# Rework of how the first-pass mask-up stack tile (`a_tile`) is masked, differenced and split into high and low parts on the Vector engine

A Trainium2 kernel in raw Bass, reviewed for correctness before it was run.

## The reference

~~~python
import numpy as np
import jax
import jax.numpy as jnp
def _softmax(x, axis=-1):
    return jax.nn.softmax(x, axis=axis)
def _gelu(x):
    return jax.nn.gelu(x, approximate=True)
def _silu(x):
    return jax.nn.silu(x)
def _sigmoid(x):
    return jax.nn.sigmoid(x)
def _layernorm(x, axis=-1, eps=1e-05):
    m = jnp.mean(x, axis=axis, keepdims=True)
    v = jnp.var(x, axis=axis, keepdims=True)
    return (x - m) / jnp.sqrt(v + eps)
def _scatter_add(tgt, idx, src, axis=0):
    return tgt.at[idx].add(src)
def _segment_sum(src, seg, n):
    return jax.ops.segment_sum(src, seg, n)
kernel_name = 'mk_flamingo_gated_d1_seqx_r4_7e32c1'
def setup_inputs(seed: int=0):
    np.random.seed(seed)
    _w = jnp.asarray
    def _rec_inputs():
        import jax
        import jax.numpy as jnp
        _rk = jax.random.key(seed)
        x = -0.0005207 + 1.001 * jax.random.normal(jax.random.fold_in(_rk, 1), (8, 256, 512), jnp.float32)
        _lenS = 256 - jax.random.randint(jax.random.fold_in(_rk, 7), (8,), 0, max(1, 256 // 4) + 1, jnp.int32)
        _lenS2 = 256 - jax.random.randint(jax.random.fold_in(_rk, 8), (8,), 0, max(1, 256 // 4) + 1, jnp.int32)
        _ctx_2048P = jax.random.normal(jax.random.fold_in(_rk, 12), (8, 16, 512), jnp.float32)
        _ctx_2048c = jax.random.dirichlet(jax.random.fold_in(_rk, 512), 0.3 * jnp.ones((16,), jnp.float32), (8, 256))
        _ctx_2048t = jnp.einsum('bsk,bkd->bsd', _ctx_2048c, _ctx_2048P)
        _ctx_2048t = _ctx_2048t * jax.lax.rsqrt(jnp.mean(jnp.square(_ctx_2048t)) + 1e-12) * 0.953939
        ctx_2048 = -5.72187e-05 + 0.999849 * (_ctx_2048t + 0.3 * jax.random.normal(jax.random.fold_in(_rk, 612), (8, 256, 512), jnp.float32))
        _validS = jnp.arange(256)[None, :] < _lenS[:, None]
        _validS2 = jnp.arange(256)[None, :] < _lenS2[:, None]
        _causal = jnp.tril(jnp.ones((256, 256), dtype=bool))
        mask_BxSx4224_bf0 = jnp.logical_not(jnp.ones((8, 256, 1056), dtype=bool))
        _g = jax.random.normal(jax.random.fold_in(_rk, 9001), (2, 1), jnp.float32)
        _g = jnp.sign(_g) * jnp.maximum(jnp.abs(_g), 1.0) + (_g == 0) * 1.0
        g_xattn = _g[0]
        g_ffn = _g[1]
        return (x, ctx_2048, mask_BxSx4224_bf0, g_xattn, g_ffn)
    x, ctx_2048, mask_BxSx4224_bf0, g_xattn, g_ffn = _rec_inputs()
    def _L0_xattn_setup():
        import jax, jax.numpy as jnp
        import numpy as np
        import math
        DIM = 512
        B, Q_LEN, KV_LEN = (8, 128, 1024)
        key = jax.random.key(seed)
        ks = jax.random.split(key, 8)
        x = jax.random.normal(ks[0], (B, Q_LEN, DIM), dtype=jnp.float32)
        mask = jnp.zeros((B, Q_LEN, KV_LEN + Q_LEN), dtype=bool)
        k_cache = jax.random.normal(ks[1], (B, KV_LEN, DIM), dtype=jnp.float32)
        v_cache = jax.random.normal(ks[2], (B, KV_LEN, DIM), dtype=jnp.float32)
        scale = 1.0 / math.sqrt(DIM)
        wq = jax.random.normal(ks[3], (DIM, DIM), dtype=jnp.float32) * scale
        wk = jax.random.normal(ks[4], (DIM, DIM), dtype=jnp.float32) * scale
        wv = jax.random.normal(ks[5], (DIM, DIM), dtype=jnp.float32) * scale
        wo = jax.random.normal(ks[6], (DIM, DIM), dtype=jnp.float32) * scale
        return {'x': x, 'mask': mask, 'k_cache': k_cache, 'v_cache': v_cache, 'wq': wq, 'wk': wk, 'wv': wv, 'wo': wo}
    _L0_xattn_all = _L0_xattn_setup()
    _L0_xattn_in = {k: v for k, v in _L0_xattn_all.items() if k in ('wq', 'wk', 'wv', 'wo')}
    del _L0_xattn_all
    def _L0_ffn_setup():
        import jax, jax.numpy as jnp
        import numpy as np
        TOP_K = 8
        NEG_INF = -1000000000.0
        key = jax.random.key(seed)
        ks = jax.random.split(key, 6)
        B, S, H, I, E, G, GS = (1, 512, 512, 352, 64, 8, 8)
        sc = 0.02
        return {'hidden_states': jax.random.normal(ks[0], (B, S, H), jnp.float32), 'gate_w': jax.random.normal(ks[1], (E, H), jnp.float32) * sc, 'mask_up_w': jax.random.normal(ks[2], (G, H, GS), jnp.float32) * sc, 'gate_proj_w': jax.random.normal(ks[3], (G, I, H), jnp.float32) * sc, 'up_proj_w': jax.random.normal(ks[4], (G, I, H), jnp.float32) * sc, 'down_proj_w': jax.random.normal(ks[5], (G, H, I), jnp.float32) * sc, 'inv_map': jnp.arange(G * GS, dtype=jnp.int64).reshape(G, GS)}
    _L0_ffn_all = _L0_ffn_setup()
    _L0_ffn_in = {k: v for k, v in _L0_ffn_all.items() if k in ('gate_w', 'mask_up_w', 'gate_proj_w', 'up_proj_w', 'down_proj_w', 'inv_map')}
    del _L0_ffn_all
    return {'x': x, 'ctx_2048': ctx_2048, 'mask_BxSx4224_bf0': mask_BxSx4224_bf0, 'g_xattn': g_xattn, 'g_ffn': g_ffn, 'L0_xattn_wq': _L0_xattn_in['wq'], 'L0_xattn_wk': _L0_xattn_in['wk'], 'L0_xattn_wv': _L0_xattn_in['wv'], 'L0_xattn_wo': _L0_xattn_in['wo'], 'L0_ffn_gate_w': _L0_ffn_in['gate_w'], 'L0_ffn_mask_up_w': _L0_ffn_in['mask_up_w'], 'L0_ffn_gate_proj_w': _L0_ffn_in['gate_proj_w'], 'L0_ffn_up_proj_w': _L0_ffn_in['up_proj_w'], 'L0_ffn_down_proj_w': _L0_ffn_in['down_proj_w'], 'L0_ffn_inv_map': _L0_ffn_in['inv_map']}
def reference(x, ctx_2048, mask_BxSx4224_bf0, g_xattn, g_ffn, L0_xattn_wq, L0_xattn_wk, L0_xattn_wv, L0_xattn_wo, L0_ffn_gate_w, L0_ffn_mask_up_w, L0_ffn_gate_proj_w, L0_ffn_up_proj_w, L0_ffn_down_proj_w, L0_ffn_inv_map):
    import jax
    import jax.numpy as jnp
    def _L0_xattn_ref(x, mask, k_cache, v_cache, wq, wk, wv, wo):
        import jax, jax.numpy as jnp
        import numpy as np
        import math
        DIM = 512
        B, Q_LEN, KV_LEN = (8, 128, 1024)
        q = jnp.einsum('bsd,ed->bse', x, wq)
        k_new = jnp.einsum('bsd,ed->bse', x, wk)
        v_new = jnp.einsum('bsd,ed->bse', x, wv)
        k = jnp.concatenate([k_cache, k_new], axis=1)
        v = jnp.concatenate([v_cache, v_new], axis=1)
        scale = 1.0 / math.sqrt(q.shape[-1])
        scores = jnp.einsum('bqd,bkd->bqk', q, k) * scale
        attn = jax.nn.softmax(scores, axis=-1)
        out = jnp.einsum('bqk,bkd->bqd', attn, v)
        return jnp.einsum('bqd,ed->bqe', out, wo)
    def _L0_ffn_ref(hidden_states, gate_w, mask_up_w, gate_proj_w, up_proj_w, down_proj_w, inv_map):
        import jax, jax.numpy as jnp
        import numpy as np
        TOP_K = 8
        NEG_INF = -1000000000.0
        B, S, H = hidden_states.shape
        x = hidden_states.reshape(-1, H)
        N = x.shape[0]
        E = gate_w.shape[0]
        scores = jax.nn.softmax(x @ gate_w.T, axis=-1)
        topk_w, topk_idx = jax.lax.top_k(scores, TOP_K)
        w_e = jnp.zeros((N, E), x.dtype).at[jnp.arange(N)[:, None], topk_idx].add(topk_w)
        flat = w_e[:, inv_map]
        scalar = flat.sum(-1)
        soft = jax.nn.softmax(jnp.where(flat == 0, NEG_INF, flat), axis=-1)
        xg = x[:, None, :] + jnp.einsum('ngi,ghi->ngh', soft, mask_up_w)
        g = jnp.einsum('ngh,gih->ngi', xg, gate_proj_w)
        u = jnp.einsum('ngh,gih->ngi', xg, up_proj_w)
        a = jax.nn.silu(g) * u
        d = jnp.einsum('ngi,ghi->ngh', a, down_proj_w)
        y = jnp.einsum('ng,ngh->nh', scalar, d)
        return y.reshape(B, S, H)
    x = x + jnp.tanh(g_xattn[0]) * _L0_xattn_ref(_layernorm(x, axis=-1), mask_BxSx4224_bf0, ctx_2048, ctx_2048, L0_xattn_wq, L0_xattn_wk, L0_xattn_wv, L0_xattn_wo)
    x = x + jnp.tanh(g_ffn[0]) * _L0_ffn_ref(_layernorm(x, axis=-1), L0_ffn_gate_w, L0_ffn_mask_up_w, L0_ffn_gate_proj_w, L0_ffn_up_proj_w, L0_ffn_down_proj_w, L0_ffn_inv_map)
    return x
_drawn_inputs = setup_inputs
def setup_inputs(seed=0):
    import zlib
    import numpy as np
    out = dict(_drawn_inputs(seed))
    spreads = {}
    factors = {'L0_ffn_gate_w': 8.0,
     'L0_ffn_mask_up_w': 8.0,
     'L0_ffn_gate_proj_w': 7.238,
     'L0_ffn_up_proj_w': 7.29,
     'L0_ffn_down_proj_w': 7.099}
    for name, (base, spread) in spreads.items():
        noise = np.random.default_rng([zlib.crc32(name.encode()), seed]).standard_normal(out[name].shape)
        drawn = base * np.exp(spread * noise) if base else spread * noise
        out[name] = jnp.asarray(drawn.astype(out[name].dtype))
    for name, factor in factors.items():
        out[name] = (out[name] * factor).astype(out[name].dtype)
    return out
~~~

## The kernel before

This version passed the check below.

Parts that the change does not touch are left out, as marked.

~~~python
from contextlib import ExitStack
import concourse.bass as bass
from concourse import mybir
ALU = mybir.AluOpType
ACT = mybir.ActivationFunctionType
AX = mybir.AxisListType
F32 = mybir.dt.float32
F32R = mybir.dt.float32r
I32 = mybir.dt.int32
P = 128
B, S, D = 8, 256, 512
DT = D // P
ST = S // P
NT = B * ST
N = B * S
KEYS = 2 * S
KT = KEYS // P
BANK = 512
E, G, GS, INNER = 64, 8, 8, 352
HALF_E = E // 2
HALF_G = G // 2
PAIRS = G * INNER // P // 2
PASSES = 2
TOKENS = N // PASSES
UNITS = PASSES * PAIRS
QUADS = 2 * UNITS
UNIT_TILES = TOKENS // P
WARM_UP = 36
SLICE = P // HALF_G
STACK = 4 * HALF_E
A_HI, A_LO, A_REST, A_HI_2 = (slice(i * HALF_E, (i + 1) * HALF_E) for i in range(4))
W_G0, W_S2, W_U0, W_S1, W_G1, W_S3, W_U1, W_S4 = range(8)
GROUP_A, GROUP_B, GROUP_C = slice(0, 3), slice(3, 6), slice(6, 8)
GROUP_A_LATER = slice(0, 2)
T1, T4, T3, T2, X00, X10, X11 = range(7)
GATE, UP, DIFF = range(3)
SUM_1, SUM_2, SUM_3, ACTED = range(4)
SCALE = float(D) ** -0.5
EPS = 1e-5
NEG_INF = -1e9
RSQRT_SEED = float(0x5F3759DF)
REFINE = 2
CUBIC = 0.375 ** 0.5
NORM_STEPS = 4 + 4 * REFINE
ROUTE_STEPS = (1, 5, 6)
ORDER = (X00, T2, X10, T1, T3, T4, X11)
HOMES = (0, 3, 1, 4, 2, 5, 6)
ROUTED_ON_ODD = (4, 5, 6, 8, 9, 10, 13, 18)
PIECE = P
PIECES = 4
# ... lines 51 to 82 left out
class Quad:
    def __init__(self, q):
        self.q = q
        self.u, self.j = divmod(q, 2)
        self.s, self.p = divmod(self.u, PAIRS)
        self.set = q % 2
        self.begins_pass = self.p == 0 and self.j == 0
        self.first_pass = self.s == 0
def layer_program(nc, x, ctx_nat, ctx_t, w_qkvo, w_gate_up, w_down, mask_up, gate_t, inv_map, gains, out):
    with ExitStack() as stack:
        def sem(name):
            return stack.enter_context(nc.semaphore(name))
# ... lines 95 to 228 left out
        wd_raw = low("wd_raw", [P, 2, D], F32)
        a_stack = low("a_stack", [STACK, 2, 3, P], F32R)
        scalars = nc.alloc_sbuf_tensor_at("scalars", [P, 2, 2, BANK], F32, offset=at_ot)
        def tokens_at(s, order):
# ... lines 233 to 251 left out
        BANKS = ((2, 3, 0), (1, 4, 5))
        bank = [stack.enter_context(nc.psum_tensor(f"bank{i}", [P, BANK], F32)) for i in range(8)]
        x2h_dram = nc.dram_tensor("x2h", (P, DT, N), F32, kind="Internal").ap()
        x2l_dram = nc.dram_tensor("x2l", (P, DT, N), F32, kind="Internal").ap()
        x2_dram = nc.dram_tensor("x2", (P, DT, N), F32, kind="Internal").ap()
        th_dram = nc.dram_tensor("token_sums_h", (P, 4, 2, N // 2), F32, kind="Internal").ap()
        tl_dram = nc.dram_tensor("token_sums_l", (P, 4, 2, N // 2), F32, kind="Internal").ap()
        soft_dram = nc.dram_tensor("soft_stacks", (STACK, 2, N), F32, kind="Internal").ap()
        scal_dram = nc.dram_tensor("scals", (NT, 2 * HALF_G, P), F32, kind="Internal").ap()
        a_dram = nc.dram_tensor("a_stacks", (2 * PAIRS, STACK, 3 * P), F32, kind="Internal").ap()
# ... lines 262 to 298 left out
        s_wd_in, s_wd_hi, s_wd_lo = map(sem, ("wd_in", "wd_hi_done", "wd_lo_done"))
        s_a, s_a_masked, s_a_diff, s_a_hi, s_a_st = map(sem, ("a_ready", "a_masked", "a_diff", "a_hi", "a_stack_done"))
        s_a_out = [sem(f"a_stored{j}") for j in range(2)]
        s_a_in = [sem(f"a_loaded{j}") for j in range(2)]
# ... lines 303 to 326 left out
        def _(sp):
# ... lines 328 to 446 left out
            for quad in quads:
# ... lines 448 to 453 left out
                if q + 1 < QUADS and not quads[q + 1].first_pass:
                    after = quads[q + 1]
                    sp.wait_ge(s_m3, q)
                    sp.dma_start(f32(a_stack[:, after.j]).rearrange("p m r -> p (m r)"),
                                 a_dram[2 * after.p + after.j]).then_inc(s_a_in[after.j], 16)
                if j == 1:
# ... lines 460 to 481 left out
                if quad.first_pass:
                    sp.wait_ge(s_a_st, q + 1)
                    sp.dma_start(a_dram[q], f32(a_stack[:, j]).rearrange("p m r -> p (m r)")).then_inc(s_a_out[j], 16)
                if q in (11, 13, 15, 17):
                    if q == 11:
# ... lines 487 to 518 left out
        def _(pool):
# ... lines 520 to 527 left out
            def context_lo(b):
                pool.wait_ge(s_kc_hi, b + 1)
                for k in range(DT):
                    last = nc.gpsimd.tensor_tensor(kt_lo[:, k, 0:S], ctxt_raw[:, k], f32(kt_hi[:, k, 0:S]), ALU.subtract)
                last.then_inc(s_kc_lo, 1)
                pool.wait_ge(s_vc_hi, b + 1)
                for t in range(ST):
                    last = nc.gpsimd.tensor_tensor(v_lo[:, t, :], ctx_raw[:, t], f32(v_hi[:, t, :]), ALU.subtract)
                last.then_inc(s_vc_lo, 1)
            pool.wait_ge(s_gate_hi, 1)
            nc.gpsimd.tensor_tensor(gate_w[:, :, 1, :], gate_raw[:], f32(gate_w[:, :, 0, :]), ALU.subtract).then_inc(s_gate_lo, 1)
            context_lo(0)
            context_lo(1)
            pool.wait_ge(s_mu_hi, 3)
            nc.gpsimd.tensor_tensor(mu[:, :, :, A_REST], mu_raw[:], f32(mu[:, :, :, A_HI]), ALU.subtract).then_inc(s_mu_lo, 1)
            def weight_sums(quad):
                raw = raw_of(quad)
                pool.wait_ge(s_w_in[quad.q % 2], 16 * (quad.q // 2 + 1))
                nc.gpsimd.tensor_tensor(raw[:, W_S1], raw[:, W_U0], raw[:, W_U1], ALU.add).then_inc(s_sums, 1)
                nc.gpsimd.tensor_tensor(raw[:, W_S3], raw[:, W_G0], raw[:, W_U0], ALU.subtract).then_inc(s_sums, 1)
                pool.wait_ge(s_sums, 4 * quad.q + 1)
                nc.gpsimd.tensor_tensor(raw[:, W_S2], raw[:, W_S1], raw[:, W_G0], ALU.subtract).then_inc(s_sums, 1)
                pool.wait_ge(s_sums, 4 * quad.q + 3)
                nc.gpsimd.tensor_tensor(raw[:, W_S4], raw[:, W_G1], raw[:, W_S2], ALU.subtract).then_inc(s_sums, 1)
            def weight_low(quad, n, group):
                pool.wait_ge(s_fw_hi, 3 * quad.q + n + 1)
                parts = [slice(w, w + 1) for w in range(group.start, group.stop)] if quad.q in (2, 3) or quad.q == 1 and n < 2 else [group]
                for part in parts:
                    last = nc.gpsimd.tensor_tensor(wgu_lo[:, part], raw_of(quad)[:, part], f32(wgu_hi[:, part]),
                                                   ALU.subtract)
                last.then_inc(s_fw_lo, 1)
            def piece_sums(i):
                raw = sums_raw[piece_home(i)]
                chunk_0, chunk_1 = raw[:, 0], raw[:, 1]
                low, high = slice(0, 2), slice(2, 4)
                pool.wait_ge(s_piece_in[piece_home(i)], 32 * (i // 2 + 1 if i < PIECES else i - PIECES + 1))
                nc.gpsimd.tensor_tensor(chunk_0[:, low], chunk_1[:, low], chunk_0[:, low],
                                        ALU.subtract).then_inc(s_piece_sum, 1)
                pool.wait_ge(s_piece_sum, 4 * i + 1)
                nc.gpsimd.tensor_tensor(chunk_1[:, low], chunk_1[:, high], chunk_1[:, low],
                                        ALU.subtract).then_inc(s_piece_sum, 1)
                pool.wait_ge(s_piece_sum, 4 * i + 2)
                nc.gpsimd.tensor_tensor(chunk_1[:, high], chunk_1[:, high], chunk_0[:, low],
                                        ALU.subtract).then_inc(s_piece_sum, 1)
                pool.wait_ge(s_piece_sum, 4 * i + 3)
                nc.gpsimd.tensor_tensor(chunk_0[:, high], chunk_0[:, high], chunk_1[:, high],
                                        ALU.subtract).then_inc(s_piece_sum, 1)
            def piece_low(i):
                pool.wait_ge(s_piece_hi, i + 1)
                for n in range(2):
                    for k in (slice(0, 2), slice(2, 4)):
                        last = nc.gpsimd.tensor_tensor(sums_lo[piece_home(i)][:, n, k], sums_raw[piece_home(i)][:, n, k],
                                                       f32(sums_hi[piece_home(i)][:, n, k]), ALU.subtract)
                last.then_inc(s_piece_lo, 1)
            for b in range(2, B):
# ... lines 583 to 592 left out
            def wd_low(u, j):
                pool.wait_ge(s_wd_hi, 2 * u + j + 1)
                hi, lo = wd_of(u)
                nc.gpsimd.tensor_tensor(lo[:, j], wd_raw[:, j], f32(hi[:, j]), ALU.subtract).then_inc(s_wd_lo, 1)
            def act_low(quad, c):
                hi, lo = at_block(quad.u, quad.j, c)
                pool.wait_ge(s_at_hi, 2 * quad.q + c + 1)
                nc.gpsimd.tensor_tensor(lo, tmp[quad.set][:, SUM_3 if c else ACTED], f32(hi),
                                        ALU.subtract).then_inc(s_at_lo, 1)
            weight_sums(quads[1])
            for quad in quads:
# ... lines 604 to 632 left out
        def _(eng):
# ... lines 634 to 754 left out
            for b in range(B):
                iteration(b, Parts(b))
                if b == 1:
                    eng.wait_ge(s_mu, 16)
                    for copied in (A_HI, A_LO, A_HI_2):
                        nc.scalar.copy(mu[:, :, :, copied], mu_raw[:]).then_inc(s_mu_hi, 1)
            def act_high(quad, c):
# ... lines 762 to 769 left out
                else:
                    eng.wait_ge(s_x2_raw_out, 16 * B)
                nc.scalar.copy(hi, tmp[quad.set][:, SUM_3 if c else ACTED]).then_inc(s_at_hi, 1)
            def late_x2_hi(r, first):
                for j in range(2):
# ... lines 775 to 792 left out
            def first_sum(quad):
                q = quad.q
                eng.wait_ge(s_m1, q + 1)
                if q >= 2:
                    eng.wait_ge(s_prod, 2 * q - 3)
                nc.scalar.copy(tmp[quad.set][:, SUM_1], bank[BANKS[quad.set][0]][:]).then_inc(s_s1, 1)
            for quad in quads:
                q, u, s = quad.q, quad.u, quad.s
                sums = tmp[quad.set]
                psum_a = bank[BANKS[quad.set][0]]
                after = quads[q + 1] if q + 1 < QUADS else None
                if q != 1:
# ... lines 805 to 882 left out
        def _(dve):
# ... lines 884 to 890 left out
            def rsqrt_of_variance(step, variance, y, width):
# ... lines 892 to 894 left out
                step(nc.vector.tensor_scalar(bits, v.bitcast(I32), 1, None, ALU.logical_shift_right))
                step(nc.vector.tensor_scalar(y.bitcast(I32), bits, -1.0, RSQRT_SEED, ALU.mult, ALU.add))
                for _ in range(REFINE):
                    step(nc.vector.tensor_tensor(z, y, y, ALU.mult))
                    step(nc.vector.scalar_tensor_tensor(out=z, in0=z, scalar=CUBIC, in1=v, op0=ALU.mult, op1=ALU.mult))
                    step(nc.vector.scalar_tensor_tensor(out=w, in0=z, scalar=1.25 / CUBIC, in1=z, op0=ALU.subtract, op1=ALU.mult))
                    step(nc.vector.scalar_tensor_tensor(out=y, in0=w, scalar=1.875, in1=y, op0=ALU.add, op1=ALU.mult))
            def norm_stats(t0, t1):
                for t in range(t0, t1):
# ... lines 904 to 911 left out
            def norm_apply(b):
                for t in range(ST):
                    n = ST * b + t
                    nc.vector.tensor_scalar(xn[:, t, :], xres[:, bass.ds(n, 1), :], mv[:, bass.ds(n, 1), 0],
                                            rstd[:, bass.ds(n, 1)], ALU.subtract, ALU.mult).then_inc(s_xn, 1)
            def lo_of(hi_done, done, value, dst, src, hi):
                dve.wait_ge(hi_done, value)
                nc.vector.tensor_tensor(dst, src, f32(hi), ALU.subtract).then_inc(done, 1)
            def norm_lo(b):
                for j in range(2):
# ... lines 922 to 929 left out
            def residual(b, t, first=4):
# ... lines 931 to 933 left out
                nc.vector.scalar_tensor_tensor(out=row, in0=bank[first + t][:], scalar=out_coef[:, t:t + 1], in1=row,
                                               op0=ALU.mult, op1=ALU.add).then_inc(s_x1, 1)
                dve.wait_ge(s_x1, n + 1)
                apart()
# ... lines 938 to 940 left out
            def norm2(r):
# ... lines 942 to 949 left out
                for t in range(ST):
                    n = ST * r + t
                    nc.vector.tensor_scalar(xn[:, t, :], xres[:, bass.ds(n, 1), :], mv_2[:, t, 0:1], rstd_2[:, t:t + 1],
                                            ALU.subtract, ALU.mult).then_inc(s_xn2, 1)
            def per_row(v, n):
                return v.unsqueeze(2).broadcast_to([P, v.shape[1], n])
            def route_centre(r, logits_bank):
# ... lines 957 to 961 left out
                route.end()
                nc.vector.tensor_tensor(prob[:], logits, per_row(tok_max[:], E), ALU.subtract).then_inc(s_centre, 1)
            def route_top(r):
                route = route_step[1]
# ... lines 966 to 968 left out
                route(nc.vector.reciprocal(tok_inv[:], tok_sum[:]))
                route(nc.vector.tensor_tensor(prob[:], prob[:], per_row(tok_inv[:], E), ALU.mult))
                apart()
                for t in range(ST):
# ... lines 973 to 978 left out
                route.end()
                nc.vector.tensor_tensor(rest[:], prob[:], rest[:], ALU.subtract).then_inc(s_we, 1)
            def route_flat(r, at=7):
                dve.wait_ge(s_flat, r + 1)
                nc.vector.tensor_copy(flat, bank[at][:, 0:ST * E].rearrange("p (t e) -> p t e", e=E)).then_inc(s_flat_sb, 1)
            soft_group = soft.rearrange("p t (g s) -> p (t g) s", s=GS)
            def route_groups(r):
                dve.wait_ge(s_flat_sb, r + 1)
                route = route_step[2]
                route.begin(r)
                route(nc.vector.tensor_scalar(soft, flat, 0.0, NEG_INF, ALU.is_equal, ALU.mult))
                route(nc.vector.tensor_tensor(soft, soft, flat, ALU.add))
                route(nc.vector.tensor_reduce(grp_max[:], soft_group, AX.X, ALU.max))
                nc.vector.tensor_tensor(soft_group, soft_group, per_row(grp_max[:], GS),
                                        ALU.subtract).then_inc(s_gcentre, 1)
            def route_scalars(r):
                by_group = flat.rearrange("p t (g s) -> p (t g) s", s=GS)
                scal_flat = scal[:].rearrange("p t h g -> p (t h g)")
                route = route_step[2]
                route(nc.vector.tensor_reduce(scal_flat, by_group, AX.X, ALU.add))
                nc.vector.tensor_scalar(scal_out[:].rearrange("p t h g -> p (t h g)"), scal_flat,
                                        gain[:, 1:2], None, ALU.mult).then_inc(s_scal, 1)
            def route_shares(r):
                route = route_step[2]
                dve.wait_ge(s_exp_grp, r + 1)
                route(nc.vector.tensor_reduce(grp_sum[:], soft_group, AX.X, ALU.add))
                route(nc.vector.reciprocal(grp_inv[:], grp_sum[:]))
                route.end()
                nc.vector.tensor_tensor(soft_group, soft_group, per_row(grp_inv[:], GS),
                                        ALU.mult).then_inc(s_soft, 1)
            def route_stack(r):
                dve.wait_ge(s_soft_hi, r + 1)
                nc.vector.tensor_tensor(stack_tok[:, :, :, A_HI_2],
                                        soft.rearrange("p t (h e) -> p t h e", h=2),
                                        f32(stack_tok[:, :, :, A_HI]), ALU.subtract).then_inc(s_stack, 1)
            def coefficient(b):
                dve.wait_ge(s_exp, 2 * b + 2)
                nc.vector.reciprocal(row_inv[:], row_sum[:]).then_inc(s_rinv, 1)
                dve.wait_ge(s_rinv, b + 1)
                nc.vector.tensor_scalar(out_coef[:], row_inv[:], gain[:, 0:1], None, ALU.mult).then_inc(s_coef, 1)
            def piece_sums(i):
                raw = sums_raw[piece_home(i)]
                chunk_0, chunk_1 = raw[:, 0], raw[:, 1]
                low, high = slice(0, 2), slice(2, 4)
                dve.wait_ge(s_piece_in[piece_home(i)], 32 * (i // 2 + 1 if i < PIECES else i - PIECES + 1))
                nc.vector.tensor_tensor(chunk_0[:, low], chunk_1[:, low], chunk_0[:, low],
                                        ALU.subtract).then_inc(s_piece_sum, 1)
                dve.wait_ge(s_piece_sum, 4 * i + 1)
                nc.vector.tensor_tensor(chunk_1[:, low], chunk_1[:, high], chunk_1[:, low],
                                        ALU.subtract).then_inc(s_piece_sum, 1)
                dve.wait_ge(s_piece_sum, 4 * i + 2)
                nc.vector.tensor_tensor(chunk_1[:, high], chunk_1[:, high], chunk_0[:, low],
                                        ALU.subtract).then_inc(s_piece_sum, 1)
                dve.wait_ge(s_piece_sum, 4 * i + 3)
                nc.vector.tensor_tensor(chunk_0[:, high], chunk_0[:, high], chunk_1[:, high],
                                        ALU.subtract).then_inc(s_piece_sum, 1)
            def iteration(b, part):
                r = b - 2
                for j in range(2):
                    at = slice(2 * j, 2 * j + 2)
                    lo_of(s_q_hi, s_q_lo, 2 * b + j + 1, qt_lo[:, at, :], bank[j][:], qt_hi[:, at, :])
                def key_lo(j):
                    at = slice(2 * j, 2 * j + 2)
                    lo_of(s_k_hi, s_k_lo, 2 * b + j + 1, kt_lo[:, at, S:KEYS], bank[2 + j][:], kt_hi[:, at, S:KEYS])
                key_lo(0)
                if part.route:
                    for j in range(2):
                        at = slice(2 * j, 2 * j + 2)
                        lo_of(s_x2_hi, s_x2_lo, 2 * r + j + 1, ot_lo[:, at, :], bank[4 + j][:], ot_hi[:, at, :])
                key_lo(1)
                if part.stack:
                    route_groups(b - 3)
                    route_scalars(b - 3)
                    route_shares(b - 3)
                    route_stack(b - 3)
                if part.next and not part.first:
                    norm_apply(b + 1)
                if part.back:
                    out_lo(b - 1)
                if part.route:
                    route_centre(r, 0)
                for t in range(ST):
                    lo_of(s_v_hi, s_v_lo, 2 * b + t + 1, v_lo[:, ST + t, :], bank[6 + t][:], v_hi[:, ST + t, :])
                if part.first:
                    for j in range(2):
                        weight_lo(3, j)
                if b in (5, 6):
                    piece_sums(2 * (b - 5))
                if part.route:
                    route_top(r)
                for t in range(ST):
                    dve.wait_ge(s_scores, 2 * b + t + 1)
                    nc.vector.tensor_reduce(neg_max[:, t:t + 1], bank[t][:], AX.X, ALU.max,
                                            negate=True).then_inc(s_max, 1)
                    dve.wait_ge(s_max, 2 * b + t + 1)
                    nc.vector.tensor_scalar(exp_bias[:, t:t + 1], neg_max[:, t:t + 1], SCALE, None,
                                            ALU.mult).then_inc(s_bias, 1)
                    if part.first and t == 0:
                        norm_lo(1)
                if b in (5, 6):
                    piece_sums(2 * (b - 5) + 1)
                if part.next and not part.first:
                    norm_lo(b + 1)
                if part.stack:
                    dve.wait_ge(s_scal_out, 16 * (b - 2))
                if part.back:
                    dve.wait_ge(s_coef, b)
                    residual(b - 1, 0)
                if part.route:
                    route_flat(r)
                if part.back:
                    residual(b - 1, 1)
                if part.back and part.next:
                    norm2(b - 1)
                coefficient(b)
                for j in range(2):
                    at = slice(2 * j, 2 * j + 2)
                    lo_of(s_pt_hi, s_pt_lo, 2 * b + j + 1, pt_lo[:, at, :], bank[6 + j][:], pt_hi[:, at, :])
                if part.first:
                    dve.wait_ge(s_xr, 16)
                    norm_stats(2 * ST, NT)
            dve.wait_ge(s_ident, 1)
            norm_stats(0, ST)
            norm_apply(0)
            weight_lo(0, 0)
            norm_lo(0)
            weight_lo(0, 1)
            for m in range(1, 3):
                for j in range(2):
                    weight_lo(m, j)
            dve.wait_ge(s_const, 4)
            step(nc.vector.tensor_scalar(row_group_i[:], row_i[:], HALF_E - 1, 3, ALU.bitwise_and,
                                         ALU.logical_shift_right))
            step(nc.vector.tensor_copy(row_group[:], row_group_i[:]))
            step(nc.vector.tensor_scalar(group_mask[:], col_group[:], row_group[:, 0:1], None, ALU.is_equal))
            dve.wait_ge(s_small, 16)
            step(nc.vector.tensor_copy(inv_f[:], inv_raw[:]))
            step(nc.vector.tensor_scalar(inv_neg[:], inv_f[:], 0.0, float(E), ALU.is_lt, ALU.mult))
            step(nc.vector.tensor_tensor(inv_f[:], inv_f[:], inv_neg[:], ALU.add))
            step(nc.vector.tensor_copy(expert_f[:], expert_i[:]))
            step(nc.vector.tensor_scalar(pick[:], inv_f[:], expert_f[:, 0:1], None, ALU.is_equal))
            step(nc.vector.tensor_tensor(fold[:], ident[:, 0:E], ident[:, E:2 * E], ALU.add))
            dve.wait_ge(s_x1_in, 16)
            norm_stats(ST, 2 * ST)
            norm_apply(1)
            dve.wait_ge(s_gain, 1)
            for b in range(B):
                iteration(b, Parts(b))
            def late_x2_lo(r, first):
                for j in range(2):
                    at = slice(2 * j, 2 * j + 2)
                    lo_of(s_x2_hi, s_x2_lo, 2 * r + j + 1, x2r_lo[:, at, :], bank[first + j][:], x2r_hi[:, at, :])
            def a_tile(quad):
                q, j = quad.q, quad.j
                scratch = a_tmp[quad.set]
                columns = group_mask[:].unsqueeze(1).broadcast_to([STACK, 2, P])
                dve.wait_ge(s_a, q + 1)
                nc.vector.tensor_tensor(scratch[:, 0:2], bank[BANKS[quad.set][2]][:, 0:2 * P].rearrange("p (m r) -> p m r", m=2),
                                        columns, ALU.mult).then_inc(s_a_masked, 1)
                dve.wait_ge(s_a_masked, q + 1)
                nc.vector.tensor_tensor(scratch[:, DIFF], scratch[:, GATE], scratch[:, UP],
                                        ALU.subtract).then_inc(s_a_diff, 1)
                if q >= 2:
                    dve.wait_ge(s_m3, q - 1)
                    dve.wait_ge(s_a_out[j], 16 * quad.p)
                dve.wait_ge(s_a_diff, q + 1)
                nc.vector.tensor_copy(a_stack[:, j], scratch[:]).then_inc(s_a_hi, 1)
                dve.wait_ge(s_a_hi, q + 1)
                nc.vector.tensor_tensor(a_stack[A_LO, j], scratch[A_LO], f32(a_stack[A_LO, j]),
                                        ALU.subtract).then_inc(s_a_st, 1)
            def scaled(quad, c, part):
                q = quad.q
                dve.wait_ge(s_prod, 2 * q + c + 1)
                if quad.p == 0:
                    dve.wait_ge(s_scal_in[quad.j], 16 * HALF_G * (quad.s + 1))
                nc.vector.tensor_tensor(part, part, scalars[:, quad.j, c], ALU.mult).then_inc(s_act, 1)
            def add_down(n):
                u, t = divmod(n, UNIT_TILES)
                row = xres[:, u // PAIRS * UNIT_TILES + t, :]
                dve.wait_ge(s_down, n + 1)
                nc.vector.tensor_tensor(row, row, bank[6 + t % 2][:], ALU.add).then_inc(s_res, 1)
            def piece_low(i):
                dve.wait_ge(s_piece_hi, i + 1)
                nc.vector.tensor_tensor(sums_lo[piece_home(i)][:], sums_raw[piece_home(i)][:], f32(sums_hi[piece_home(i)][:]),
                                        ALU.subtract).then_inc(s_piece_lo, 1)
            def second_sum(quad):
                q = quad.q
                sums = tmp[quad.set]
                dve.wait_ge(s_s1, q + 1)
                dve.wait_ge(s_m6, q + 1)
                nc.vector.tensor_tensor(sums[:, SUM_2], sums[:, SUM_1], bank[BANKS[quad.set][1]][:],
                                        ALU.add).then_inc(s_s2, 1)
            def second_activations(quad):
                sums = tmp[quad.set]
                dve.wait_ge(s_silu_1, quad.q + 1)
                dve.wait_ge(s_c22, quad.q + 1)
                nc.vector.tensor_tensor(sums[:, SUM_3], sums[:, SUM_3], sums[:, SUM_2], ALU.mult).then_inc(s_prod, 1)
                scaled(quad, 1, sums[:, SUM_3])
            for quad in quads:
                q = quad.q
                sums = tmp[quad.set]
                psum_b, psum_c = bank[BANKS[quad.set][1]], bank[BANKS[quad.set][2]]
                below = 4 * (q - 2)
                early = early_tiles(q)
                if q not in (1, 2):
                    second_sum(quad)
                    if q == 0:
                        norm2(B - 2)
                        out_lo(B - 1)
                    if quad.first_pass:
                        a_tile(quad)
                if late_sum(q - 1):
                    add_down(below - 1)
                if q == 0:
                    late_x2_lo(B - 2, 4)
                if q == 2:
                    route_centre(B - 2, 7)
                if q == 4:
                    route_centre(B - 1, 7)
                if q == 6:
                    route_flat(B - 2)
                if q == 10:
                    route_flat(B - 1)
                dve.wait_ge(s_m7, q + 1)
                if quad.first_pass:
                    dve.wait_ge(s_a_st, q + 1)
                if q >= 2:
                    dve.wait_ge(s_at_lo, 2 * q - 2)
                nc.vector.tensor_tensor(sums[:, SUM_3], sums[:, SUM_1], psum_b[:], ALU.add).then_inc(s_s3, 1)
                if q == 0:
                    dve.wait_ge(s_coef, B)
                    for t in range(ST):
                        residual(B - 1, t, first=6)
                dve.wait_ge(s_s3, q + 1)
                dve.wait_ge(s_m5, q + 1)
                nc.vector.tensor_tensor(sums[:, SUM_3], sums[:, SUM_3], psum_c[:], ALU.add).then_inc(s_c22, 1)
                if q == 0:
                    dve.wait_ge(s_x2, NT - 2)
                    norm2(B - 1)
                if q == 1:
                    second_activations(quads[0])
                    late_x2_lo(B - 1, 6)
                for n in range(early):
                    add_down(below + n)
                if q == 3:
                    route_top(B - 2)
                if q == 4:
                    dve.wait_ge(s_scal_out, 16 * (B - 3))
                    route_groups(B - 3)
                if q == 5:
                    route_scalars(B - 3)
                    route_shares(B - 3)
                if q == 6:
                    route_stack(B - 3)
                if q == 7:
                    route_top(B - 1)
                if q == 8:
                    dve.wait_ge(s_scal_out, 16 * (B - 2))
                    route_groups(B - 2)
                if q == 9:
                    route_scalars(B - 2)
                if q == 10:
                    route_shares(B - 2)
                if q == 12:
                    route_stack(B - 2)
                if q == 13:
                    dve.wait_ge(s_scal_out, 16 * (B - 1))
                    route_groups(B - 1)
                if q == 14:
                    route_scalars(B - 1)
                if q == 15:
                    route_shares(B - 1)
                if q == 17:
                    route_stack(B - 1)
                if q in (12, 14, 16, 18):
                    piece_low(PIECES + (q - 12) // 2)
                dve.wait_ge(s_m4, q + 1)
                nc.vector.tensor_tensor(sums[:, SUM_1], sums[:, SUM_1], psum_b[:], ALU.add).then_inc(s_c21, 1)
                if q == 0:
                    second_sum(quads[1])
                dve.wait_ge(s_c21, q + 1)
                dve.wait_ge(s_silu_0, q + 1)
                nc.vector.tensor_tensor(sums[:, ACTED], sums[:, ACTED], sums[:, SUM_1], ALU.mult).then_inc(s_prod, 1)
                scaled(quad, 0, sums[:, ACTED])
                dve.wait_ge(s_m3, q + 1)
                nc.vector.tensor_tensor(sums[:, SUM_2], sums[:, SUM_2], psum_c[:], ALU.add).then_inc(s_c12, 1)
                if q == 0:
                    a_tile(quads[1])
                if q >= 2:
                    for n in range(early, 3):
                        add_down(below + n)
                if q == 1:
                    second_sum(quads[2])
                    a_tile(quads[2])
                if q >= 1:
                    second_activations(quad)
                if q >= 2 and not late_sum(q):
                    add_down(below + 3)
            for n in range(UNIT_TILES * (UNITS - 1), UNIT_TILES * UNITS):
                add_down(n)
        @block.tensor
        def _(pe):
            def mm(out_ap, pairs):
                return accumulate(nc, out_ap, pairs)
            def project_t(m, b0, ready, j, lands=None):
                for e in (2 * j, 2 * j + 1):
                    pairs = split_products(lambda k: w_hi(m)[:, k, e * P:(e + 1) * P], lambda k: w_lo(m)[:, k, e * P:(e + 1) * P],
                                           lambda k: xnt_hi[:, k, :], lambda k: xnt_lo[:, k, :], range(DT))
                    for n, (stationary, moving) in enumerate(pairs):
                        if lands is not None and e == 2 * j and n % 6 == 0:
                            pe.wait_ge(s_xnt_lo, 2 * lands + 1 + n // 6)
                        last = nc.tensor.matmul(bank[b0 + e // 2][:, (e % 2) * S:(e % 2 + 1) * S], stationary, moving,
                                                start=n == 0, stop=n == len(pairs) - 1)
                    if e % 2:
                        last.then_inc(ready, 1)
            def first_transposes():
                for t in range(ST):
# ... lines 1296 to 1454 left out
            def soft_product(out_bank, quad, m, c):
                return nc.tensor.matmul(out_bank[:], a_stack[:, quad.j, m, :], soft_t[:, quad.j, c, :],
                                        start=False, stop=True, skip_group_check=True)
            def a_products(quad, out_bank):
# ... lines 1459 to 1481 left out
            def banks_of(quad):
                return [bank[n] for n in BANKS[quad.set]]
            def product_1(quad):
                q, psum_a = quad.q, banks_of(quad)[0]
# ... lines 1486 to 1511 left out
            def product_5(quad):
                q, psum_c = quad.q, banks_of(quad)[2]
                if quad.first_pass:
                    pe.wait_ge(s_a_masked, q + 1)
                product(psum_c, W_S1, quad, 3, True).then_inc(s_p5, 1)
            def product_7(quad):
# ... lines 1518 to 1520 left out
            def soft_products(quad):
# ... lines 1522 to 1527 left out
                if quad.p == 0:
                    pe.wait_ge(s_soft_in[j], 16 * (s + 1))
                soft_product(psum_c, quad, UP, 1).then_inc(s_m5, 1)
                soft_product(psum_a, quad, GATE, 0).then_inc(s_c11, 1)
            def product_4(quad):
                q, psum_b = quad.q, banks_of(quad)[1]
                pe.wait_ge(s_fw_lo, 3 * q + 3)
                pe.wait_ge(s_s3, q + 1)
                product(psum_b, W_U1, quad, 5, False)
                soft_product(psum_b, quad, UP, 0).then_inc(s_m4, 1)
            def product_3(quad):
                q, psum_c = quad.q, banks_of(quad)[2]
                pe.wait_ge(s_c22, q + 1)
                product(psum_c, W_S4, quad, 6, False)
                soft_product(psum_c, quad, DIFF, 1).then_inc(s_m3, 1)
            quad, after = quads[0], quads[1]
            product_1(quad)
# ... lines 1545 to 1630 left out
def kernel(**inputs):
# ... lines 1632 to 1660 left out
    args = [nc.dram_tensor(name, value.shape, mybir.dt.from_np(value.dtype), kind="ExternalInput").ap()
            for name, value in arrays.items()]
    out = nc.dram_tensor("out", (B, S, D), F32, kind="ExternalOutput").ap()
# ... lines 1664 to 1667 left out
~~~

## The change

The change shortens the dependent chain that builds each `a_stack` tile. The rounded high parts are no longer copied from the fp32 scratch. The gate and up planes are produced by a second masked multiply straight from PSUM into the float32r stack, and the difference plane by a subtraction that writes the stack directly. The fp32 difference in scratch is now computed only on the `A_LO` rows, the only rows the low-part subtraction reads. `s_a_diff` now counts two steps per tile, and `s_a_masked` marks the last read of the PSUM bank.

~~~diff
--- before.py
+++ after.py
@@ -1132,18 +1132,21 @@
                 q, j = quad.q, quad.j
                 scratch = a_tmp[quad.set]
                 columns = group_mask[:].unsqueeze(1).broadcast_to([STACK, 2, P])
                 dve.wait_ge(s_a, q + 1)
-                nc.vector.tensor_tensor(scratch[:, 0:2], bank[BANKS[quad.set][2]][:, 0:2 * P].rearrange("p (m r) -> p m r", m=2),
-                                        columns, ALU.mult).then_inc(s_a_masked, 1)
-                dve.wait_ge(s_a_masked, q + 1)
-                nc.vector.tensor_tensor(scratch[:, DIFF], scratch[:, GATE], scratch[:, UP],
-                                        ALU.subtract).then_inc(s_a_diff, 1)
+                raw = bank[BANKS[quad.set][2]][:, 0:2 * P].rearrange("p (m r) -> p m r", m=2)
+                nc.vector.tensor_tensor(scratch[:, 0:2], raw, columns, ALU.mult).then_inc(s_a_diff, 1)
                 if q >= 2:
                     dve.wait_ge(s_m3, q - 1)
                     dve.wait_ge(s_a_out[j], 16 * quad.p)
-                dve.wait_ge(s_a_diff, q + 1)
-                nc.vector.tensor_copy(a_stack[:, j], scratch[:]).then_inc(s_a_hi, 1)
+                nc.vector.tensor_tensor(a_stack[:, j, 0:2], raw, columns, ALU.mult).then_inc(s_a_masked, 1)
+                dve.wait_ge(s_a_diff, 2 * q + 1)
+                nc.vector.tensor_tensor(scratch[A_LO, DIFF], scratch[A_LO, GATE], scratch[A_LO, UP],
+                                        ALU.subtract).then_inc(s_a_diff, 1)
+                nc.vector.tensor_tensor(a_stack[:, j, DIFF], scratch[:, GATE], scratch[:, UP],
+                                        ALU.subtract).then_inc(s_a_hi, 1)
+                dve.wait_ge(s_a_diff, 2 * q + 2)
+                dve.wait_ge(s_a_masked, q + 1)
                 dve.wait_ge(s_a_hi, q + 1)
                 nc.vector.tensor_tensor(a_stack[A_LO, j], scratch[A_LO], f32(a_stack[A_LO, j]),
                                         ALU.subtract).then_inc(s_a_st, 1)
             def scaled(quad, c, part):
~~~

## The check

The check is the build for the chip, then a run in the instruction-level simulator with its race detector on. The run must end, and the outputs must be finite and agree with the reference within bounds. The ways it can end:

A. it passes
B. a data race: two accesses to the same memory (SBUF, PSUM or DRAM) that nothing orders, a PSUM bank conflict among them
C. a semaphore race: a wait that different increments can meet, or an increment or clear that is not ordered with a wait and can change what the wait sees
D. deadlock or hang: instructions wait on each other for ever, whether the build finds the cycle, the simulator stops, or the run times out
E. NaN or inf turns up in an output or on the way
F. wrong values: finite, but they differ from the reference by more than the check allows
G. a read of memory that was never written or still holds another tile's data, or an access out of bounds
H. the build refuses the kernel: no space, an operand or instruction that the hardware rules do not allow, or a check of the builder such as low-precision accumulation
I. the chip stops the program with an error

## The review, before the run

**PSUM bank under the raw tile (highest risk).** `raw` lives in `bank[BANKS[quad.set][2]]`, bank 0 or 5, and is now read twice. The next writer is `product_5`, which holds on `pe.wait_ge(s_a_masked, q + 1)`. That increment moved to the second multiply, so the PE cannot overwrite the bank before the later read completes. The first read increments only `s_a_diff`, but it precedes the second on the same in-order engine. The kernel already relies on this kind of ordering: `context_lo` on Pool signals several writes through `last.then_inc`. `s_a_masked` still rises once per tile, so the PE threshold is unchanged.

**Deadlock from the moved increment.** `s_a_masked` now fires after `dve.wait_ge(s_m3, q - 1)` and `dve.wait_ge(s_a_out[j], 16 * quad.p)`. `product_5(q)` therefore newly depends on both.
- `s_m3 >= q - 1` means `product_3(q-2)` is done. That product uses the same bank in which `s_a` for q announces its result, so it has to precede it on the PE.
- `s_a_out[j]` needs the store of tile q-2, which SP issues after `s_a_st >= q - 1`. Vector has already produced that.
- Vector blocked at these waits in the old version too, so the only new edge is SP's store q-2 to `product_5(q)`. A cycle would need SP, at or before iteration q-2, to wait for PE work from `product_5(q)` onward. "The visible SP waits in that range concern earlier quads; the omitted SP lines are unseen." This place deserves the least trust.

**Semaphore counts.** Calls run in order: tiles 0 and 1 in iteration 0, tile 2 in iteration 1, then 3 to 21. `PAIRS` is 11, so there are 22 first-pass tiles and none later.
- `s_a_diff`: tile q raises it to 2q+1, then 2q+2. The waits are `2 * q + 1` and `2 * q + 2`, and each tile ends by waiting for its second increment. For q=21 these are 43 and 44.
- `s_a_hi`, `s_a_masked` and `s_a_st` each rise once per tile and are waited at q+1.
- Only Vector increments these four. No other wait on `s_a_diff` appears in the code shown.

**Scratch hazards.** Both subtractions read `scratch[..., GATE]` and `UP` after `s_a_diff >= 2q+1`. The final subtraction reads `scratch[A_LO]` after 2q+2, which covers `DIFF`. `DIFF` on the other three row groups is no longer written, and no visible instruction reads it there. Reuse by tile q+2 follows `dve.wait_ge(s_a_st, q + 1)` from tile q's iteration.

**Stack hazards.** The first write to `a_stack[:, j, 0:2]` comes after the `s_m3` and `s_a_out` waits, so neither the PE's reads nor the outgoing DMA of tile q-2 is overtaken. For q of 2, `p` is 1 and the threshold is 16, exactly one store. For q of 0 and 1 the removed waits were on Vector's own semaphores, so no cross-engine order is lost. The final in-place subtraction waits for `s_a_masked` (planes 0 and 1) and `s_a_hi` (plane 2). `s_a_st` therefore still covers every write that SP's store waits for.

**Numerics.** Gate and up were fp32 products rounded by a copy; now the same product is rounded on output. The difference is the same fp32 subtraction rounded once. The low part is still fp32 scratch minus the rounded value, so results should be identical.

**Operand rules.** `raw` is the only PSUM input of either multiply. `A_LO` operands all start at partition 32, so the two SBUF inputs share a quadrant, as the Trainium skill's VectorE page advises. Shapes are [128, 2, 128], [128, 128], [32, 128] and [32, 3, 128] on both sides. Other Vector `tensor_tensor` instructions already write the float32r split operands, and the old copy wrote `a_stack` itself.

Chances: A 0.91, B 0.03, C 0.01, D 0.02, E 0.005, F 0.01, G 0.005, H 0.01, I 0.00.

Forecast: A

## The result

The version passed the check. It also gave the right result on a Trainium2 chip.

## Which parts matter

Each of these was run through the same check:

- the change without its part at lines 1144 to 1145 (from `dve.wait_ge(s_a_diff, q + 1)`) of the kernel before: read memory that it had not written, or went out of bounds ("RuntimeError: Attempt to read data for sbuf tensor a_tmp0_142 (id: 99) accessed memory that's potentially conflicting with /   - qt_lo_99 (line 104, ")

## Why

**The PSUM bank read twice.** `raw` views `bank[BANKS[quad.set][2]]`, and both masked multiplies now read it. The next writer in that bank is `product_5`, held by `pe.wait_ge(s_a_masked, q + 1)`. The increment moved to the second multiply, the one into `a_stack[:, j, 0:2]`. When the PE passes that wait, the later read is finished, and the first read stands ahead of it in the same in-order Vector queue. Leaving `then_inc(s_a_masked, 1)` on the first multiply would have let `product_5` write while the second multiply still read (not run).

**The difference plane of scratch.** After the change only `scratch[A_LO, DIFF]` is written. The other three row groups of that plane are never written by the code shown. This is safe because `a_stack[:, j, DIFF]` is computed from `GATE` and `UP`, which the first multiply fills on all rows, and the last subtraction reads only `scratch[A_LO]`.

The run with a part left out supports this. It kept the new first multiply but also the old copy, `nc.vector.tensor_copy(a_stack[:, j], scratch[:])`. That copy reads the whole of scratch, `DIFF` included, with no instruction left in `a_tile` to fill it. The simulator refused the read of `a_tmp0_142`, naming `qt_lo_99` as the conflicting tensor, which suggests that the bytes last belonged to attention data at an overlapping address. So the narrowed write depends on the copy being replaced. In that variant nothing visible raises `s_a_masked` either, so `product_5` would have had nothing to release it, but the read failed first.

**The doubled count.** `s_a_diff` now rises twice per tile. Tile q starts at 2q, the first multiply makes it 2q+1, and the `A_LO` subtraction makes it 2q+2. The waits ask for `2 * q + 1` and `2 * q + 2`. In the code shown only Vector raises it, and each tile waits for its own second step before it ends. The old threshold `q + 1` would have held nothing back from tile 1 on: tile 3 would ask for 4 with the count already at 6 (not run).

**The in-place subtraction.** `a_stack[A_LO, j]` is read and overwritten after both `dve.wait_ge(s_a_masked, q + 1)` for planes 0 and 1 and `dve.wait_ge(s_a_hi, q + 1)` for `DIFF`. Formerly one copy wrote all three planes, so `s_a_hi` alone was enough. Because the subtraction follows every write, `s_a_st` still covers the whole tile for the SP store.

**Reuse of the stack slot.** From tile 2 on, the first write to `a_stack` comes after `dve.wait_ge(s_m3, q - 1)` and `dve.wait_ge(s_a_out[j], 16 * quad.p)`. Had the second multiply stood above those waits, it could have overwritten a tile that the outgoing DMA still read (not run).

**No cycle.** From tile 2 on, Vector waits in `a_tile(q)` for `product_3` of q-2 and for the store of tile q-2, and only afterwards releases `product_5` of q on the PE. The run ended, so neither depends on `product_5` of q. The exact PE and SP order lies in lines left out.

**Numbers.** The stack receives the same product and the same difference, rounded to float32r at the write instead of by a copy. The outputs agreed within the bounds. Bit identity with the earlier version was not tested, and no speed was measured in what is shown.

## On a chip

Program order on Vector does not by itself make a result visible to the next Vector instruction; the Trainium skill's VectorE page says that the pipeline drain alone does not guarantee this on trn2. The code puts a semaphore wait before each such read in `a_tile`, and the chip run gave the right result. That run does not show that a float32r write rounds the same from a multiply as from a copy on the chip; it shows only that the result was right.

## The review in hindsight

The review was right. Its deciding steps were following `s_a_masked` to the second read of the bank and counting `s_a_diff` as 2q+1 and 2q+2 against the two waits.

It also saw that "`DIFF` on the other three row groups is no longer written, and no visible instruction reads it there". The run with a part left out bears on exactly this point: once a full copy of scratch is put back, the read is refused.

One support was weak. For the order of the two PSUM reads it added `context_lo` as a precedent, which runs on Pool and signals writes. The in-order Vector queue, which the review also named, is the argument that applies. The conclusion stands.

## What to carry to other kernels

When a write is narrowed to some rows or planes of a buffer, list every later read of that buffer and check that none spans the part no longer written; in the run with a part left out, a full-tile copy left in place read bytes that conflicted with another tensor. When an added instruction reads the same bank again, check that the semaphore that releases the bank cannot rise before every read of it has finished; here it moved to the later of two reads in one in-order queue. When a semaphore gains a second increment per trip, recompute every threshold from the total count.
